# A change to a kernel

A Trainium2 kernel in Tile for eight cores. Each change is traced through the code before it is run; then its result is given, and at the end why.

## The inputs

The reference program's inputs, by name, type and shape, before any split over the cores:

~~~text
x: bfloat16 [4, 512, 64, 64]
L0_conv_wq: bfloat16 [128, 512]
L0_conv_bq: bfloat16 [128]
L0_conv_wk: bfloat16 [128, 512]
L0_conv_bk: bfloat16 [128]
L0_conv_wv: bfloat16 [128, 512]
L0_conv_bv: bfloat16 [128]
L0_conv_wo: bfloat16 [512, 128]
L0_conv_bo: bfloat16 [512]
L1_conv_W1: bfloat16 [128, 512]
L1_conv_s1: bfloat16 [128]
L1_conv_b1: bfloat16 [128]
L1_conv_Wr: bfloat16 [32, 128]
L1_conv_sr: bfloat16 [32]
L1_conv_br: bfloat16 [32]
L1_conv_Ws: bfloat16 [392, 32]
L1_conv_bs: bfloat16 [392]
L1_conv_W3: bfloat16 [512, 128]
L1_conv_s3: bfloat16 [512]
L1_conv_b3: bfloat16 [512]
~~~

## The kernel

This version passes the check below.

~~~python
import ml_dtypes
import numpy as np
import concourse.bass as bass
import concourse.tile as tile
from concourse import mybir
from concourse.libnrt import ArmIdentity, get_dma_mask_from_physical
BF = mybir.dt.bfloat16
F32 = mybir.dt.float32
ACT = mybir.ActivationFunctionType
ALU = mybir.AluOpType
ENG = mybir.EngineType
ALL = [list(range(8))]
PIECES = [[(0, 8)], [(29, 3), (8, 1)], [(25, 4), (9, 2)], [(11, 8)], [(19, 4)], [(23, 2)]]
SLOT = {}
for _p in PIECES:
    for _r0, _n in _p:
        for _r in range(_r0, _r0 + _n):
            SLOT[_r] = len(SLOT)
IN_SBUF = (2, 3, 4, 5, 6)
def input_shard_spec():
    return {"x": (("core_a", "core_b"), None, None, None)}
def kernel(tc, ins, outs):
    nc = tc.nc
    out = outs[0]
    by_logical = {a.logical: a.pa for a in (ArmIdentity(k, n=128) for k in range(128))}
    gm = np.zeros((128, 2), np.float32)
    gm[:, 0] = (np.arange(128) % 32) < 16
    gm[:, 1] = 1 - gm[:, 0]
    hm = np.zeros((2, 128, 2), np.float32)
    hm[0, :, 1] = 1.0
    hm[1, :, 0] = 1.0
    ident_d = nc.inline_tensor(np.eye(128).astype(ml_dtypes.bfloat16), name="ident_d")
    gm_d = nc.inline_tensor(gm, name="gm_d")
    hm_d = nc.inline_tensor(hm, name="hm_d")
    ctxs = []
    def enter(c):
        ctxs.append(c)
        return c.__enter__()
    sb = enter(tc.sbuf_pool(name="sb", bufs=1))
    wk = enter(tc.sbuf_pool(name="wk", bufs=2))
    pS = enter(tc.tile_pool(name="pS", bufs=3, space=bass.MemoryType.PSUM))
    pA = enter(tc.tile_pool(name="pA", bufs=1, space=bass.MemoryType.PSUM))
    pM = enter(tc.tile_pool(name="pM", bufs=3, space=bass.MemoryType.PSUM))
    dr = enter(tc.tile_pool(name="dr", bufs=1, space=bass.MemoryType.DRAM))
    lands = [sb.tile([128, 7, 1024], BF, name=f"land{c}") if c in IN_SBUF
             else dr.tile([7, 128, 1024], BF, name=f"land{c}") for c in range(8)]
    def land(u, q):
        return lands[u][:, q, :] if u in IN_SBUF else lands[u][q]
    K = [sb.tile([128, 2048], BF, name=f"K{i}") for i in range(2)]
    Vx = [sb.tile([128, 16, 129], BF, name=f"Vx{i}") for i in range(2)]
    ysend = sb.tile([128, 2, 192], BF, name="ysend")
    yrecv = sb.tile([128, 2, 192], BF, name="yrecv")
    yrecv2 = sb.tile([128, 2, 192], BF, name="yrecv2")
    mine = sb.tile([1, 8], BF, name="mine")
    every = sb.tile([1, 8, 8], BF, name="every")
    lands2 = [dr.tile([7, 128, 1024], BF, name=f"again{c}") for c in range(8)]
    cc = enter(tc.collective(replica_groups=ALL, shared_outs=[l[:] for l in lands] + [K[1][:], Vx[1][:], yrecv[:], yrecv2[:], every[:]] + [l[:] for l in lands2], sems=30))
    SK, SV, SY, SF, SY2, SU2 = cc.sems[24:30]
    WAVES = (((1, 2, 4), 16 * 2 + 8), ((3, 5, 6), 16 + 8 * 2), ((7,), 8))
    wave_of = {r: i for i, (ranks, _) in enumerate(WAVES) for r in ranks}
    hs = nc.sync.partition_id() % 2
    xin = ins["x"][0].rearrange("(t p) h w -> p t (h w)", p=128)
    ident = sb.tile([128, 128], BF, name="ident")
    def load(name, shape, src, eng=None):
        t = sb.tile(shape, BF, name=name)
        (eng or nc.scalar).dma_start(t[:], src)
        return t
    x_sb = sb.tile([128, 4, 2048], BF, name="x_sb")
    def load_x(r0, n):
        nc.sync.dma_start(x_sb[:, :, r0 * 64:(r0 + n) * 64], xin[:, :, bass.ds(hs * 2048 + r0 * 64, n * 64)])
    wk_n = load("wk_n", [128, 512], ins["L0_conv_wk"][:, :])
    nc.scalar.dma_start(ident[:], ident_d[:, :])
    load_x(0, 8)
    wq_n = load("wq_n", [128, 512], ins["L0_conv_wq"][:, :])
    wv_n = load("wv_n", [128, 512], ins["L0_conv_wv"][:, :])
    for r0 in (24, 8, 16):
        load_x(r0, 8)
    def vec(name, n, key, eng=None):
        if n <= 128:
            return load(name, [n, 1], ins[key].rearrange("(p o) -> p o", o=1), eng or nc.gpsimd)
        return load(name, [128, n // 128], ins[key].rearrange("(t p) -> p t", p=128), eng or nc.gpsimd)
    bk = vec("bk", 128, "L0_conv_bk")
    bvb = load("bvb", [128, 128], ins["L0_conv_bv"].rearrange("(o d) -> o d", o=1).broadcast_to([128, 128]), nc.gpsimd)
    bq = vec("bq", 128, "L0_conv_bq")
    w1_n = load("w1_n", [128, 512], ins["L1_conv_W1"][:, :], nc.sync)
    wo_n = load("wo_n", [128, 4, 128], ins["L0_conv_wo"].rearrange("(t p) d -> p t d", p=128), nc.sync)
    w3_n = load("w3_n", [128, 4, 128], ins["L1_conv_W3"].rearrange("(t p) d -> p t d", p=128), nc.sync)
    wr_n = load("wr_n", [32, 128], ins["L1_conv_Wr"][:, :], nc.gpsimd)
    ws_n = sb.tile([98, 4, 97], BF, name="ws_n")
    nc.gpsimd.memset(ws_n[:], 0.0)
    for o in (0, 64):
        nc.gpsimd.dma_start(ws_n[:, :, o:o + 32], ins["L1_conv_Ws"].rearrange("(t p) d -> p t d", p=98))
        nc.gpsimd.dma_start(ws_n[:, :, o + 32:o + 33], ins["L1_conv_bs"].rearrange("(t p o) -> p t o", p=98, o=1))
    s1 = vec("s1", 128, "L1_conv_s1", nc.scalar)
    b1 = vec("b1", 128, "L1_conv_b1", nc.scalar)
    sr = vec("sr", 32, "L1_conv_sr", nc.scalar)
    brr = sb.tile([97, 1], BF, name="brr")
    nc.gpsimd.memset(brr[:], 1.0)
    for o in (0, 64):
        nc.scalar.dma_start(brr[o:o + 32, :], ins["L1_conv_br"].rearrange("(p o) -> p o", o=1))
    bo = vec("bo", 512, "L0_conv_bo", nc.sync)
    s3 = vec("s3", 512, "L1_conv_s3", nc.sync)
    b3 = vec("b3", 512, "L1_conv_b3", nc.sync)
    gmask = sb.tile([128, 2], F32, name="gmask")
    nc.sync.dma_start(gmask[:], gm_d[:, :])
    hmask = sb.tile([128, 2], F32, name="hmask")
    nc.sync.dma_start(hmask[:], hm_d[bass.ds(hs, 1), :, :].rearrange("o p f -> (o p) f"))
    def f32c(name, t):
        o = sb.tile(list(t.shape), F32, name=name)
        nc.gpsimd.tensor_copy(o[:], t[:])
        return o
    def transp4(name, src_aps, width):
        n = len(src_aps)
        ps = pM.tile([128, 4, 128], BF, name="m")
        o = sb.tile([128, n, src_aps[0].shape[0]], BF, name=name)
        for i, a in enumerate(src_aps):
            nc.tensor.transpose(ps[:width, i, :a.shape[0]], a, ident[:a.shape[0], :a.shape[0]])
        nc.vector.tensor_copy(o[:width], ps[:width, :n, :src_aps[0].shape[0]])
        return o
    bk32 = f32c("bk32", bk)
    bq32 = f32c("bq32", bq)
    nc.gpsimd.memset(Vx[0][:, :, 128:129], 1.0)
    Q = sb.tile([128, 2048], BF, name="Q")
    zr = sb.tile([128, 16, 1], F32, name="zr")
    ones = sb.tile([128, 8], BF, name="ones")
    nc.gpsimd.memset(ones[:], 1.0)
    def proj(dst, wT, px, bias):
        ps = pM.tile([128, 512], F32, name="m")
        for t in range(4):
            nc.tensor.matmul(ps[:], wT[:, t, :], x_sb[:, t, px:px + 512], start=(t == 0), stop=(t == 3))
        nc.scalar.activation(dst[:, px:px + 512], ps[:], ACT.Identity, bias=bias[:, 0:1])
    def qproj(r0):
        ps = pM.tile([128, 512], F32, name="m")
        for t in range(4):
            nc.tensor.matmul(ps[:], wqT[:, t, :], x_sb[:, t, r0 * 64:r0 * 64 + 512], start=(t == 0), stop=(t == 3))
        i = 0
        while i < 8:
            n = 1
            while i + n < 8 and SLOT[r0 + i + n] == SLOT[r0 + i] + n:
                n += 1
            d = SLOT[r0 + i] * 64
            nc.scalar.activation(Q[:, d:d + n * 64], ps[:, i * 64:(i + n) * 64], ACT.Identity, bias=bq32[:, 0:1])
            i += n
    def vproj(px):
        ps = pM.tile([128, 4, 128], F32, name="m")
        for i in range(4):
            for t in range(4):
                nc.tensor.matmul(ps[:, i, :], x_sb[:, t, px + i * 128:px + (i + 1) * 128], wvT[:, t, :],
                                 start=(t == 0), stop=(t == 3))
        bv4 = bvb[:].rearrange("p (o d) -> p o d", o=1).broadcast_to([128, 4, 128])
        nc.vector.tensor_tensor(Vx[0][:, px // 128:px // 128 + 4, 0:128], ps[:], bv4, ALU.add)
    def to_sibling(dst, src, sem, n=16):
        for arm in tc.SwitchCoreId([ENG.Pool], n=128):
            t = by_logical[arm.logical ^ 1]
            m = get_dma_mask_from_physical(arm.pa.phys, t.phys)
            assert bin(m).count("1") == n
            cc.remote_dma(dst, src, remote_sem=sem, pid=t.pnc, routing_id=t.rid, dma_engine_mask=m)
        cc.wait_inc(sem, n, acquire=[dst])
    ms = tc.manual_schedule(engines={ENG.PE})
    ms.__enter__()
    zeros = sb.tile([128, 512], BF, name="zeros")
    nc.vector.memset(zeros[:], 0.0)
    def warm(n, w=512):
        ps = pS.tile([128, 512], F32, name="S")
        for _ in range(n):
            nc.tensor.matmul(ps[:, :w], zeros[:, 0:128], zeros[:, :w], start=True, stop=True)
    warm(8)
    transposed = {}
    for nm, w in (("wkT", wk_n), ("wqT", wq_n), ("wvT", wv_n)):
        transposed[nm] = transp4(nm, [w[:, i * 128:(i + 1) * 128] for i in range(4)], 128)
    wkT, wqT, wvT = transposed["wkT"], transposed["wqT"], transposed["wvT"]
    warm(3)
    proj(K[0], wkT, 0, bk32)
    qproj(0)
    proj(K[0], wkT, 24 * 64, bk32)
    vproj(0)
    proj(K[0], wkT, 8 * 64, bk32)
    vproj(24 * 64)
    proj(K[0], wkT, 16 * 64, bk32)
    to_sibling(K[1][:], K[0][:], SK)
    vproj(8 * 64)
    vproj(16 * 64)
    to_sibling(Vx[1][:], Vx[0][:], SV)
    w = {}
    w1s = sb.tile([128, 512], BF, name="w1s")
    w3s = sb.tile([128, 4, 128], BF, name="w3s")
    wrs = sb.tile([32, 128], BF, name="wrs")
    wrT = sb.tile([128, 97], BF, name="wrT")
    wowT = sb.tile([128, 128], BF, name="wowT")
    bias1 = sb.tile([128, 1], F32, name="bias1")
    bias_o = sb.tile([128, 4], F32, name="bias_o")
    wsp = sb.tile([97, 4, 192], BF, name="wsp")
    nc.gpsimd.memset(wrT[:], 0.0)
    nc.gpsimd.memset(wsp[:], 0.0)
    s1f, b1f, srf, s3f = (f32c(n, t) for n, t in (("s1f", s1), ("b1f", b1), ("srf", sr), ("s3f", s3)))
    brf = f32c("brf", brr)
    nc.vector.tensor_scalar(w1s[:], w1_n[:], s1f[:, 0:1], None, ALU.mult)
    for i in range(4):
        nc.vector.tensor_scalar(w3s[:, i, :], w3_n[:, i, :], s3f[:, i:i + 1], None, ALU.mult)
    nc.vector.tensor_scalar(wrs[:], wr_n[:], srf[:, 0:1], None, ALU.mult)
    nc.vector.tensor_tensor(bias_o[:], bo[:], b3[:], ALU.add)
    def w_a():
        w["w1sT"] = transp4("w1sT", [w1s[:, i * 128:(i + 1) * 128] for i in range(4)], 128)
    def w_b():
        w["woT"] = transp4("woT", [wo_n[:, i, :] for i in range(4)], 128)
    def w_c():
        w["w3sT"] = transp4("w3sT", [w3s[:, i, :] for i in range(4)], 128)
    def w_d():
        ps = pM.tile([128, 128], BF, name="m")
        nc.tensor.transpose(ps[:, 0:32], wrs[:], ident[:32, :32])
        for o in (0, 64):
            nc.vector.tensor_copy(wrT[:, o:o + 32], ps[:, 0:32])
    def w_e():
        ps = pM.tile([128, 512], F32, name="m")
        for t in range(4):
            nc.tensor.matmul(ps[:, 0:128], wo_n[:, t, :], w["w1sT"][:, t, :], start=(t == 0), stop=(t == 3))
        nc.vector.tensor_copy(wowT[:], ps[:, 0:128])
    def w_f():
        ps = pM.tile([128, 512], F32, name="m")
        for t in range(4):
            nc.tensor.matmul(ps[:, 0:1], w["w1sT"][:, t, :], bo[:, t:t + 1], start=(t == 0), stop=(t == 3))
        nc.vector.tensor_tensor(bias1[:], ps[:, 0:1], b1f[:], ALU.add)
    def w_g():
        ps = pM.tile([128, 4, 128], BF, name="m")
        for i in range(4):
            nc.tensor.transpose(ps[:97, i, :98], ws_n[:, i, :], ident[:98, :98])
        for g in range(8):
            p0 = 64 * (g // 4)
            nc.vector.tensor_copy(
                wsp[p0:p0 + 33, g % 4, 23:135].rearrange("p (i j) -> p i j", j=16)[:, :, 0:7],
                ps[p0:p0 + 33, g // 2, (g % 2) * 49:(g % 2) * 49 + 49].rearrange("p (i j) -> p i j", i=7))
    def w_q(r0):
        return lambda: qproj(r0)
    WEIGHTS = [w_q(24), w_q(8), w_a, w_b, w_e, w_f, w_c, w_q(16), w_d, w_g]
    ypad = sb.tile([128, 38, 72], BF, name="ypad")
    nc.gpsimd.memset(ypad[:], 0.0)
    Y2 = sb.tile([128, 8, 38, 16], BF, name="Y2")
    O = sb.tile([128, 2048], BF, name="O")
    LAG = 3
    pend = []
    norm = {}
    def steps(pi):
        runs = PIECES[pi]
        n = sum(nr for _, nr in runs) * 64
        q = Q[:, SLOT[runs[0][0]] * 64:SLOT[runs[0][0]] * 64 + n]
        nq = n // 128
        per = 512 // n
        accs = []
        def step(k0):
            S = pS.tile([128, per, n], F32, name="S")
            kb = K[k0 // 16]
            for k in range(per):
                kk = (k0 + k) % 16
                nc.tensor.matmul(S[:, k, :], kb[:, kk * 128:(kk + 1) * 128], q, start=True, stop=True)
            P = wk.tile([128, per, n], BF, name="P", bufs=5)
            nc.scalar.activation(P[:], S[:], ACT.Exp)
            def av():
                if k0 == 0:
                    accs.extend(pA.tile([128, 2, 256], F32, name=f"acc{i}") for i in range((nq + 1) // 2))
                for k in range(per):
                    kt = k0 + k
                    for i in range(nq):
                        nc.tensor.matmul(accs[i // 2][:, i % 2, 0:129], P[:, k, i * 128:(i + 1) * 128], Vx[kt // 16][:, kt % 16, :],
                                         start=(kt == 0 and i % 2 == 0), stop=(kt == 31), skip_group_check=True)
                if k0 + per == 32:
                    ons = []
                    for h in range((nq + 1) // 2):
                        m = min(2, nq - 2 * h)
                        i0 = SLOT[runs[0][0]] // 2 + 2 * h
                        rz = zr[:, i0:i0 + m, :]
                        nc.vector.reciprocal(rz, accs[h][:, :m, 128:129])
                        for i in range(m):
                            on = wk.tile([128, 128], BF, name="on", bufs=8)
                            if h:
                                nc.scalar.activation(on[:], accs[h][:, i, 0:128], ACT.Copy, scale=zr[:, i0 + i, :])
                            else:
                                nc.vector.tensor_scalar(on[:], accs[h][:, i, 0:128], zr[:, i0 + i, :], None, ALU.mult)
                            ons.append(on)
                    norm[pi] = ons
            pend.append(av)
            if len(pend) > LAG:
                pend.pop(0)()
        return [lambda k0=k0: step(k0) for k0 in range(0, 32, per)]
    def drain():
        while pend:
            pend.pop(0)()
    def o_q(pi):
        def f():
            ps = pM.tile([128, 512], BF, name="m")
            for i, on in enumerate(norm[pi]):
                nc.tensor.transpose(ps[:, i * 128:(i + 1) * 128], on[:], ident[:])
            o = 0
            for r0, nr in PIECES[pi]:
                nc.vector.tensor_copy(O[:, r0 * 64:(r0 + nr) * 64], ps[:, o * 64:(o + nr) * 64])
                o += nr
        return f
    def spread(p0, p1):
        for o in range(2):
            src = ypad[:, p0:p1, 8 * o:8 * o + 64].rearrange("p r (t w) -> p t r w", w=16)
            dst = Y2[:, :, p0:p1, :].rearrange("p (t o) r w -> p o t r w", o=2)[:, o]
            nc.vector.tensor_copy(dst, src)
    def y_q(r0, nr, after=None):
        px, n = r0 * 64, nr * 64
        st = {}
        def f0():
            st["ps"] = ps = pM.tile([128, 512], F32, name="m")
            for t in range(4):
                nc.tensor.matmul(ps[:, :n], w["w1sT"][:, t, :], x_sb[:, t, px:px + n], start=(t == 0), stop=False)
        def f1():
            ps = st["ps"]
            nc.tensor.matmul(ps[:, :n], wowT[:], O[:, px:px + n], start=False, stop=True)
            nc.vector.tensor_scalar(ypad[:, 3 + r0:3 + r0 + nr, 3:67], ps[:, :n].rearrange("p (r w) -> p r w", w=64),
                                    bias1[:, 0:1], 0.0, ALU.add, ALU.max)
            spread(3 + r0, 3 + r0 + nr)
            if after:
                after()
        return [f0, f1]
    bands = {}
    band_tiles = {}
    def band_q(parts, tail=False):
        nt = sum(nr for _, nr in parts) * 4
        if parts[0] not in band_tiles:
            band_tiles[parts[0]] = (sb.tile([97, 16, nt], BF, name=f"tt{parts[0][0]}"),
                                    sb.tile([128, 8, 16, nt], BF, name=f"band{parts[0][0]}"))
        tt, band = band_tiles[parts[0]]
        t0 = 0
        res = []
        for r0, nr in parts:
            def f(r0=r0, nr=nr, t0=t0):
                nb = nr // 2
                n = nr * 64
                ps = pM.tile([128, 512], F32, name="m")
                nc.tensor.matmul(ps[:97, :n], wrT[:], ypad[:, 3 + r0:3 + r0 + nr, 3:67], start=True, stop=True)
                for ra in range(2):
                    src = ps[:97, :n].rearrange("p (b a t w) -> p a b t w", b=nb, a=2, t=8)[:, ra]
                    dst = tt[:, ra * 8:(ra + 1) * 8, t0:t0 + nb * 8].rearrange("p w (b t) -> p b t w", b=nb)
                    nc.vector.tensor_scalar(dst, src, brf[:, 0:1], 0.0, ALU.add, ALU.max)
            res.append(f)
            for b in range(nr // 2):
                bands[r0 // 2 + b] = (band, t0 + b * 8)
            t0 += nr * 4
        na = 16 if nt <= 32 else 8
        for p in range(4):
            for a0 in range(0, 16, na):
                def g(p=p, a0=a0):
                    pss = [pM.tile([128, na, nt], F32, name="m"),
                           pS.tile([128, na, nt], F32, name="S") if tail == 2 and p % 2 else
                           pA.tile([128, na, nt], F32, name="acc1") if tail else pM.tile([128, na, nt], F32, name="m")]
                    for a in range(na):
                        s = 23 - ((a0 + a) // 8) * 16 - (a0 + a) % 8
                        for qd in range(2):
                            nc.tensor.matmul(pss[qd][:, a, :], wsp[64 * qd:64 * qd + 33, p, s:s + 128],
                                             tt[64 * qd:64 * qd + 33, a0 + a, :], start=True, stop=True, tile_position=(64 * qd, 0))
                    nc.vector.tensor_copy(band[:, p, a0:a0 + na, :], pss[0][:])
                    nc.scalar.copy(band[:, 4 + p, a0:a0 + na, :], pss[1][:])
                res.append(g)
        return res
    def out_view(q, u):
        b, h = q // 2, q % 2
        return out[b].rearrange("(t p) (e r) w -> e p t (r w)", p=128, e=16)[h * 8 + u]
    def unit_q(u, tail=False, send_to=None):
        st = {}
        def window(r):
            rb = 2 * u + r
            ps = (pS if u > 4 and tail else pM).tile([128, 8, 128], BF, name="S" if u > 4 and tail else "m")
            for t in range(8):
                nc.tensor.transpose(ps[:, t, :], Y2[:, t, 2 * rb:2 * rb + 8, :].rearrange("p r w -> p (r w)"), ident[:])
            st[r] = yw = wk.tile([128, 8, 128], BF, name="yw", bufs=4)
            if tail and r:
                nc.scalar.copy(yw[:], ps[:])
            else:
                nc.vector.tensor_copy(yw[:], ps[:])
        def main(r):
            if r == 0:
                st["ps"] = pM.tile([128, 2, 256], F32, name="m")
            ps = st["ps"]
            band, t0 = bands[2 * u + r]
            for t in range(8):
                for j in range(4):
                    o = ps[32 * j:32 * j + 32, :, r * 128:(r + 1) * 128].rearrange(
                        "p g (a w) -> p g a w", a=2)[:, :, :, 8 * t:8 * t + 8]
                    nc.tensor.matmul(o, st[r][:, t, 32 * j:32 * j + 32],
                                     band[:, 2 * j:2 * j + 2, :, t0 + t].rearrange("p g a -> p (g a)"),
                                     start=True, stop=True, tile_position=(0, 32 * j))
            if r == 1:
                st["inv"] = inv = wk.tile([128, 256], BF, name="inv", bufs=3)
                tmp = wk.tile([128, 256], F32, name="tmp")
                if tail:
                    nc.scalar.activation(tmp[:], ps[:, 0, :], ACT.Copy, scale=gmask[:, 0:1])
                else:
                    nc.vector.tensor_scalar(tmp[:], ps[:, 0, :], gmask[:, 0:1], None, ALU.mult)
                nc.vector.scalar_tensor_tensor(inv[:], ps[:, 1, :], gmask[:, 1:2], tmp[:], ALU.mult, ALU.add)
        def attn_proj(oh):
            px = u * 256
            st[2 + oh] = ps = (pS if tail and oh else pM).tile([128, 2, 256], F32, name="S" if tail and oh else "m")
            for o in range(2):
                ob = 2 * oh + o
                nc.tensor.matmul(ps[:, o, :], w["woT"][:, ob, :], O[:, px:px + 256], start=(o == 0), stop=False,
                                 skip_group_check=True)
                if tail and not oh:
                    nc.tensor.matmul(ps[:, o, :], ident[:], x_sb[:, ob, px:px + 256], start=False, stop=False,
                                     skip_group_check=True)
        def inv_proj(oh):
            px = u * 256
            if oh == 0:
                st["osb"] = wk.tile([128, 4, 256], BF, name="osb", bufs=3)
            osb, ps = st["osb"], st[2 + oh]
            for o in range(2):
                ob = 2 * oh + o
                nc.tensor.matmul(ps[:, o, :], w["w3sT"][:, ob, :], st["inv"][:], start=False, stop=True, skip_group_check=True)
            for o in range(2):
                ob = 2 * oh + o
                if tail and not oh:
                    nc.scalar.activation(osb[:, ob, :], ps[:, o, :], ACT.Identity, bias=bias_o[:, ob:ob + 1])
                else:
                    nc.vector.scalar_tensor_tensor(osb[:, ob, :], ps[:, o, :], bias_o[:, ob:ob + 1], x_sb[:, ob, px:px + 256],
                                                   ALU.add, ALU.add)
            if oh == 1:
                (send_to or send)(osb)
        def send(osb):
            for arm in tc.SwitchCoreId([ENG.Pool, ENG.SP], n=128):
                r = arm.logical % 8
                if r == 0:
                    nc.sync.dma_start(out=out_view(0, u), in_=osb[:])
                    for i, (qs, n) in enumerate(WAVES):
                        cc.wait_inc(cc.sems[8 * i + u], n, acquire=[land(u, q - 1) for q in qs])
                        for q in qs:
                            nc.sync.dma_start(out=out_view(q, u), in_=land(u, q - 1).rearrange("p (t n) -> p t n", t=4))
                else:
                    t = by_logical[arm.logical - r]
                    m = get_dma_mask_from_physical(arm.pa.phys, t.phys)
                    cc.remote_dma(land(u, r - 1), osb[:], remote_sem=cc.sems[8 * wave_of[r] + u], pid=t.pnc, routing_id=t.rid, dma_engine_mask=m)
        def both(f):
            def g():
                f(0)
                f(1)
            return g
        if tail:
            fin = [both(attn_proj), both(inv_proj)]
        else:
            fin = [lambda: (attn_proj(0), inv_proj(0)), lambda: (attn_proj(1), inv_proj(1))]
        return [lambda: window(0), lambda: window(1), lambda: main(0), lambda: main(1), *fin]
    def send_top():
        nc.vector.tensor_copy(ysend[:, 0, :].rearrange("p (r w) -> p r w", w=64), ypad[:, 3:6, 3:67])
    def send_bottom():
        nc.vector.tensor_copy(ysend[:, 1, :].rearrange("p (r w) -> p r w", w=64), ypad[:, 32:35, 3:67])
        to_sibling(yrecv[:], ysend[:], SY)
    def halo(yrecv=yrecv):
        for i, p0 in ((1, 0), (0, 35)):
            nc.vector.tensor_scalar(ypad[:, p0:p0 + 3, 3:67], yrecv[:, i, :].rearrange("p (r w) -> p r w", w=64),
                                    hmask[:, 1 - i:2 - i], None, ALU.mult)
            spread(p0, p0 + 3)
    def keep():
        warm(1)
    def weave(pi, pre, fill):
        att = steps(pi)
        done = 0
        lead = LAG if pi else 0
        for i, a in enumerate(att):
            if pi and i == LAG:
                for f in pre:
                    f()
            a()
            want = len(fill) * (i + 1 - lead) // max(1, len(att) - lead) if i >= lead else 0
            while done < want:
                fill[done]()
                done += 1
    def send_halo():
        nc.vector.tensor_copy(ysend[:, 0, :].rearrange("p (r w) -> p r w", w=64), ypad[:, 3:6, 3:67])
        nc.vector.tensor_copy(ysend[:, 1, :].rearrange("p (r w) -> p r w", w=64), ypad[:, 32:35, 3:67])
        to_sibling(yrecv[:], ysend[:], SY)
    y = {r0: y_q(r0, n, send_halo if r0 == 29 else None)
         for r0, n in ((0, 8), (29, 3), (8, 1), (25, 4), (9, 2), (11, 8), (19, 4), (23, 2))}
    b0 = band_q([(0, 8), (26, 6), (8, 2)])
    b2 = band_q([(10, 8)], True)
    b3 = band_q([(18, 4)], True)
    b4 = band_q([(22, 4)], 2)
    U = {u: unit_q(u, u >= 4) for u in range(8)}
    def none():
        pass
    weave(0, [], WEIGHTS[:6])
    weave(1, WEIGHTS[6:], [y[0][0], o_q(0), y[0][1]])
    weave(2, [y[29][0], y[8][0]], [none, none, o_q(1), none, y[29][1], y[8][1], b0[0], none, none, none, none, none, none, none, halo, none])
    weave(3, [y[25][0], y[9][0]],
          [o_q(2), none, y[25][1], y[9][1], U[0][0], *b0[1:4], U[0][1], *b0[4:], *U[0][2:], *U[7], *U[1][:4]])
    ms.__exit__(None, None, None)
    ms = tc.manual_schedule(engines={ENG.PE, ENG.Activation, ENG.DVE})
    ms.__enter__()
    weave(4, [*U[1][4:], y[11][0]],
          [o_q(3), keep, y[11][1], keep, b2[0], keep, b2[1], keep, b2[2], U[2][0], b2[3], U[2][1], b2[4], keep, *U[2][2:],
           *U[3][:2]])
    weave(5, [*U[3][2:4], y[19][0]],
          [o_q(4), U[3][4], y[19][1], U[3][5], b3[0], U[4][0], b3[1], U[4][1]])
    drain()
    okb = sb.tile([128, 1], BF, name="okb")
    def check_rows():
        ok = wk.tile([128, 16], F32, name="ok")
        z = zr[:].rearrange("p a o -> p (a o)")
        nc.vector.tensor_scalar(ok[:], z, 1e-30, None, ALU.is_gt)
        nc.vector.scalar_tensor_tensor(ok[:], z, 1e20, ok[:], ALU.is_lt, ALU.mult)
        with nc.allow_low_precision("0 or 1"):
            nc.vector.tensor_reduce(okb[:], ok[:], mybir.AxisListType.X, ALU.min)
    def check():
        ps = pM.tile([128, 512], F32, name="m")
        nc.tensor.matmul(ps[:1, 0:8], okb[:], ones[:], start=True, stop=True)
        nc.vector.tensor_scalar(mine[:], ps[:1, 0:8], 127.5, None, ALU.is_lt)
        cc.remote_dma_broadcast_einops(every[:], mine[:], remote_sem=SF, repeat="R p f -> S p R f")
    tailq = [b3[2], y[23][0], keep, b3[3], o_q(5), keep, b3[4], y[23][1], U[4][4], U[4][2], b4[0], U[4][3], keep, check_rows,
             b4[1], U[4][5], U[5][0], b4[2], b4[3], U[5][1], U[5][2], b4[4], U[5][4], check, U[5][3], U[6][0], keep, U[6][1],
             U[5][5], U[6][2], U[6][3], U[6][4], keep, U[6][5]]
    for f in tailq:
        f()
    ms.__exit__(None, None, None)
    any_bad = wk.tile([1, 1], F32, name="any_bad")
    bad_i = wk.tile([1, 1], mybir.dt.int32, name="bad_i")
    cc.wait_inc(SF, 16, acquire=[every[:]])
    nc.vector.tensor_reduce(any_bad[:], every[:].rearrange("p r f -> p (r f)"), mybir.AxisListType.X, ALU.max)
    nc.vector.tensor_copy(bad_i[:], any_bad[:])
    bad = nc.values_load(bad_i[0:1, 0:1], engines=(ENG.PE, ENG.Activation, ENG.DVE, ENG.Pool), min_val=0, max_val=1)
    row_of = {v: k for k, v in SLOT.items()}
    def attention_max(i):
        q = Q[:, i * 128:(i + 1) * 128]
        mx = wk.tile([128, 8], F32, name="mx")
        nm = wk.tile([128, 1], F32, name="nm")
        def scores(c):
            S = pS.tile([128, 512], F32, name="S")
            nc.tensor.matmul(S[:], q, K[c // 4][:, (c % 4) * 512:(c % 4) * 512 + 512], start=True, stop=True)
            return S
        for c in range(8):
            S = scores(c)
            nc.vector.tensor_reduce(mx[:, c:c + 1], S[:], mybir.AxisListType.X, ALU.max)
        nc.vector.tensor_reduce(nm[:], mx[:], mybir.AxisListType.X, ALU.max)
        nc.vector.tensor_scalar(nm[:], nm[:], -1.0, None, ALU.mult)
        acc = pA.tile([128, 2, 256], F32, name="acc0")
        for c in range(8):
            S = scores(c)
            P = wk.tile([128, 512], BF, name="P", bufs=5)
            nc.scalar.activation(P[:], S[:], ACT.Exp, bias=nm[:, 0:1])
            pt = pM.tile([128, 4, 128], BF, name="m")
            for k in range(4):
                nc.tensor.transpose(pt[:, k, :], P[:, k * 128:(k + 1) * 128], ident[:])
            PT = wk.tile([128, 4, 128], BF, name="P", bufs=5)
            nc.vector.tensor_copy(PT[:], pt[:])
            for k in range(4):
                kt = 4 * c + k
                nc.tensor.matmul(acc[:, 0, 0:129], PT[:, k, :], Vx[kt // 16][:, kt % 16, :], start=(kt == 0), stop=(kt == 31))
        nc.vector.reciprocal(zr[:, i, :], acc[:, 0, 128:129])
        on = wk.tile([128, 128], BF, name="on", bufs=8)
        nc.vector.tensor_scalar(on[:], acc[:, 0, 0:128], zr[:, i, :], None, ALU.mult)
        po = pM.tile([128, 128], BF, name="m")
        nc.tensor.transpose(po[:], on[:], ident[:])
        for k in range(2):
            r = row_of[2 * i + k]
            nc.vector.tensor_copy(O[:, r * 64:r * 64 + 64], po[:, k * 64:k * 64 + 64])
    with tc.If(bad != 0, preferred_fallthrough_block=False):
        for i in range(16):
            attention_max(i)
        for r0 in range(0, 32, 8):
            for f in y_q(r0, 8):
                f()
        nc.vector.tensor_copy(ysend[:, 0, :].rearrange("p (r w) -> p r w", w=64), ypad[:, 3:6, 3:67])
        nc.vector.tensor_copy(ysend[:, 1, :].rearrange("p (r w) -> p r w", w=64), ypad[:, 32:35, 3:67])
        to_sibling(yrecv2[:], ysend[:], SY2)
        halo(yrecv2)
        for parts in ([(0, 8), (26, 6), (8, 2)], [(10, 8)], [(18, 4)], [(22, 4)]):
            for f in band_q(parts):
                f()
        for u in range(8):
            def send2(osb, u=u):
                for arm in tc.SwitchCoreId([ENG.Pool], n=128):
                    r = arm.logical % 8
                    if r == 0:
                        nc.gpsimd.dma_start(out=out_view(0, u), in_=osb[:])
                    else:
                        t = by_logical[arm.logical - r]
                        m = get_dma_mask_from_physical(arm.pa.phys, t.phys)
                        cc.remote_dma(lands2[u][r - 1], osb[:], remote_sem=SU2, pid=t.pnc, routing_id=t.rid, dma_engine_mask=m)
            for f in unit_q(u, False, send2):
                f()
        for arm in tc.SwitchCoreId([ENG.Pool], n=128):
            if arm.logical % 8 == 0:
                cc.wait_inc(SU2, 8 * (16 * 3 + 8 * 4), acquire=[l[:] for l in lands2])
                for u in range(8):
                    for q in range(1, 8):
                        nc.gpsimd.dma_start(out=out_view(q, u), in_=lands2[u][q - 1].rearrange("p (t n) -> p t n", t=4))
    for c in reversed(ctxs):
        c.__exit__(None, None, None)
~~~

## The check

Each version is built for the chip and then run in the instruction-level simulator with its race detector on. The run must end, and the outputs must be finite and agree with the reference within bounds. A version can fail by a data race, a semaphore race, a deadlock, NaN or inf, wrong values, a read of memory that it has not written, or a refusal by the build. The simulator fills memory that was never written with NaN and refuses most reads of bytes that still belong to an earlier tile. Tile gives a tile its slot at its first write; tiles of one tag take their slots in the order in which the code first writes them, while other ready work may be reordered; a deadlock over slots is found when the kernel is built.

## Change 1, to the kernel above

~~~diff
--- before.py
+++ after.py
@@ -392,7 +392,8 @@
                 nc.vector.scalar_tensor_tensor(inv[:], ps[:, 1, :], gmask[:, 1:2], tmp[:], ALU.mult, ALU.add)
         def attn_proj(oh):
             px = u * 256
-            st[2 + oh] = ps = (pS if tail and oh else pM).tile([128, 2, 256], F32, name="S" if tail and oh else "m")
+            pool, name = ((pA, "acc0"), (pS, "S"))[oh] if tail and u < 7 else ((pM, "m"), (pS, "S"))[oh] if tail else (pM, "m")
+            st[2 + oh] = ps = pool.tile([128, 2, 256], F32, name=name)
             for o in range(2):
                 ob = 2 * oh + o
                 nc.tensor.matmul(ps[:, o, :], w["woT"][:, ob, :], O[:, px:px + 256], start=(o == 0), stop=False,
@@ -473,7 +474,7 @@
          for r0, n in ((0, 8), (29, 3), (8, 1), (25, 4), (9, 2), (11, 8), (19, 4), (23, 2))}
     b0 = band_q([(0, 8), (26, 6), (8, 2)])
     b2 = band_q([(10, 8)], True)
-    b3 = band_q([(18, 4)], True)
+    b3 = band_q([(18, 4)], 2)
     b4 = band_q([(22, 4)], 2)
     U = {u: unit_q(u, u >= 4) for u in range(8)}
     def none():
@@ -505,9 +506,9 @@
         nc.tensor.matmul(ps[:1, 0:8], okb[:], ones[:], start=True, stop=True)
         nc.vector.tensor_scalar(mine[:], ps[:1, 0:8], 127.5, None, ALU.is_lt)
         cc.remote_dma_broadcast_einops(every[:], mine[:], remote_sem=SF, repeat="R p f -> S p R f")
-    tailq = [b3[2], y[23][0], keep, b3[3], o_q(5), keep, b3[4], y[23][1], U[4][4], U[4][2], b4[0], U[4][3], keep, check_rows,
-             b4[1], U[4][5], U[5][0], b4[2], b4[3], U[5][1], U[5][2], b4[4], U[5][4], check, U[5][3], U[6][0], keep, U[6][1],
-             U[5][5], U[6][2], U[6][3], U[6][4], keep, U[6][5]]
+    tailq = [b3[2], y[23][0], b3[3], keep, o_q(5), b3[4], U[4][4], y[23][1], U[4][2], keep, U[4][3], b4[0], keep, U[5][0], b4[1],
+             U[4][5], b4[2], b4[3], keep, U[5][1], U[5][2], b4[4], U[5][4], keep, U[5][3], U[6][0], check_rows, U[5][5], U[6][1],
+             U[6][2], check, U[6][4], U[6][3], keep, U[6][5]]
     for f in tailq:
         f()
     ms.__exit__(None, None, None)
~~~

### Trace

1. The hunks.
 - `attn_proj`: for tail units with u < 7, the oh = 0 tile moves from pM "m" to pA "acc0"; oh = 1 stays in pS "S". u = 7 and non-tail units keep their pools.
 - `b3 = band_q([(18, 4)], 2)`: for odd p, the second PSUM tile moves from "acc1" to "S".
 - `tailq`: reordered; it touches tags m, S, acc0, acc1, the `yw`/`inv`/`osb` tiles, `okb`, and the sends on Pool/SP.

2. Does the conditional pick legal tiles? `A[oh] if tail and u < 7 else B[oh] if tail else (pM, "m")` groups to the right, so each arm yields a (pool, name) pair. Name "acc0" matches `f"acc{i}"` with i = 0, of the same shape [128, 2, 256] F32: 2 × 256 × 4 = 2048 B, one bank. PSUM stays 3 + 2 + 3 = 8 banks. Closed.

3. Can accumulation in acc0 inherit old attention sums? o = 0 starts with `start=(o == 0)`. By the Trainium skill's PSUM page, that clears the bits of the whole bank on the written quadrants, here all four. Then o = 0 accumulates x, and the first matmul of o = 1 finds clear bits and overwrites. `inv_proj` adds to both halves, and no other start falls in that bank in between. Closed.

4. Who holds acc0 when U[4][4] first writes it? Piece 5 is (23, 2): n = 128, nq = 1, so its only accumulator is acc0. Its last av runs in `drain()`, where `reciprocal` and `tensor_scalar` read it. These precede `tailq` in the manual order of PE, ACT and DVE. U[7] runs in weave 3, while piece 3 (nq = 4) owns acc0 and acc1, but the test `u < 7` keeps it in pM/pS. Closed.

5. Does any tag run out of slots in the new `tailq`? No PSUM tile is open at its start: U[3] is finished, and U[4]'s windows are already copied.
 - b3[2] (p = 1): m and S, released. y[23][0]: one m open. b3[3]: m, acc1, released. keep: S. o_q(5): a second m, released. b3[4]: m, S, released.
 - U[4][4]: acc0 and one S open. y[23][1] closes its m. U[4][2] opens m; keep takes a second S; U[4][3] closes m.
 - b4[0], keep, U[5][0], b4[1]: transient m, S, acc1, with one S held. U[4][5] reads acc0 on ACT and S on DVE; both close.
 - b4[2], b4[3], keep, U[5][1]: transient. U[5][2] opens m; b4[4] takes a second m and an S. U[5][4] takes acc0, free since U[4][5], and S. U[5][3] closes m; U[6][0] takes a second S; U[5][5] closes acc0 and S.
 - U[6][2] opens m; check takes a second m. U[6][4] takes acc0 and S; U[6][3] closes m; keep uses S; U[6][5] closes.
 The peaks are m 2 of 3, S 2 of 3, acc0 1 and acc1 1. No release waits on an instruction that comes after the new claimant.

6. Are any producers now late?
 - U[4][4] reads O rows 16–19: pieces 3 and 4, copied by o_q(3) and o_q(4).
 - U[4][3] needs `bands[9]`, from b3, complete at b3[4].
 - b4[0] reads ypad rows 22–25; y[23][1] comes before it. U[5][0] needs y rows 17–24, also after y[23][1].
 - U[5][2] uses `bands[10]` (b3); U[5][3] uses `bands[11]`, complete at b4[4]; U[6][2] uses `bands[12]` (b4); U[6][3] uses `bands[13]` (b0).
 - U[5][4] needs O rows 20–23; row 23 comes from o_q(5), earlier.
 - check reads `okb` after check_rows, and `zr` is whole after `drain()`.
 Every old entry is present once. Closed.

7. Do b3's row tiles collide in PSUM? The matmuls with `tile_position=(64 * qd, 0)` write `pss[qd]`: qd = 0 goes to m and qd = 1 to S or acc1. Two live tiles occupy different banks, so the two row tiles never share one. `nc.scalar.copy` out of S is a legal PSUM read. Closed.

8. SBUF rings: `yw` (4) holds U4's two plus U5's first at most; U[5][1] comes after U[4][3] frees two. `inv` and `osb` (3 each) are written once per unit in order 4, 5, 6. Closed.

9. Does moving check behind U[5][5] make a wait cycle between cores? The broadcast now follows the unit 5 send in code. Rank 0's wait there needs the other ranks' unit 5 sends, and these also precede check and the SF wait on those ranks. No sender needs SF first. Counts and unit order are unchanged. Closed.

10. Fallback: `attention_max` takes "acc0" after U[6][5]'s ACT read; `unit_q(u, False, send2)` stays in pM. Closed.

11. The riskiest new access is U[4][4]'s first write to the single acc0 slot; `drain()` before `tailq`, and U[4][5] before U[5][4], close it. No fault was found; the forecast is that the version passes.

Verdict before the run: it passes the check (chance of passing: 90 in 100).

### Result

The version passed the check.

## Why change 1 passed

A near version deadlocked:

~~~text
concourse.bass_interp.DeadlockException: Deadlock detected!
Tile acc0_2437 (needed by I-2438, InstMatmult from kernel.py::399) is waiting for a slot of tag 'acc0' (without tag= or offset=, a tile's tag is its name) of pool 'pA' (bufs=1); all of that tag's slots are held by acc0_1571.
If the tiles on a line above must be live at the same time, raise bufs= for their tag or give some of them another tag.
Core 0, ins I-2439, InstMatmult from kernel.py::402 deadlocked waiting for instruction I-2438, InstMatmult from kernel.py::399 to start in instruction I-2439
[cut]
~~~

From that version to this one:

~~~diff
--- before.py
+++ after.py
@@ -393,5 +393,5 @@
         def attn_proj(oh):
             px = u * 256
-            pool, name = ((pA, "acc0"), (pS, "S"))[oh] if tail else (pM, "m")
+            pool, name = ((pA, "acc0"), (pS, "S"))[oh] if tail and u < 7 else ((pM, "m"), (pS, "S"))[oh] if tail else (pM, "m")
             st[2 + oh] = ps = pool.tile([128, 2, 256], F32, name=name)
             for o in range(2):
~~~

The place most exposed is acc0, a tag of pool pA with `bufs=1`. `unit_q(u, u >= 4)` also makes U[7] a tail unit, but its steps are woven into weave 3, not `tailq`. There piece 3 (11, 8) has n = 512 and nq = 4, so its accumulators are acc0 and acc1. With 32 steps and 30 fills, U[7][4] lands at step index 27, when the `av` calls have run only up to k0 = 24; PE is scheduled by hand, so the rest come later.

The near version wrote `((pA, "acc0"), (pS, "S"))[oh] if tail`. U[7]'s first `attn_proj` matmul then needed the acc0 slot ahead, in PE order, of piece 3's last matmuls into acc0; DVE reads acc0, and so frees it, only after those. The message says this: acc0_2437 waits, and acc0_1571 (piece 3's, the acc0 tile that the code writes just before) holds the only slot. The rule, from the code's setup and the message, is that in a fixed PE order a one-slot tag cannot be claimed ahead of instructions that its holder's last use needs.

`if tail and u < 7` sends U[7]'s oh = 0 tile back to pM "m". The remaining `attn_proj` claims, U[4], U[5] and U[6], come after `drain()`, and in `tailq` each `U[k][5]` precedes the next `U[k+1][4]`. Chip behaviour: not run.

The trace in hindsight. Step 4 decided it: it placed U[7] in weave 3 against piece 3's acc0 and closed it with `u < 7`; the near run shows what that test prevents. Step 5's slot count holds on recount.

Step 6: "Every old entry is present once" is false for `keep`: the old `tailq` has 5, the new one 6 (34 entries become 35); each of the other 29 is present once. Its "ypad rows 22–25" are y rows: `3 + r0` makes them ypad rows 25–28.

Step 8: "holds U4's two plus U5's first at most" is false: U[4][2] and U[4][3] both precede U[5][0], so at most 2 `yw` tiles await use, of 4. U[4][3] itself frees one tile, not two; U[4][2] frees the other.

None of these changes the result. The pass settles, for the simulator, the slot order and the moved check.

To carry over. When a helper that several call sites share is moved to a one-slot PSUM tag, find each unit that meets the condition and where its steps run, including one woven in early; compare that place with the tag's holder in the fixed PE order.
